# A change to a kernel

A Trainium2 kernel in raw Bass. Each change is traced through the code before it is run; then its result is given, and at the end why.

## The inputs

From the reference program:

~~~python
kernel_name = 'mk_prb_d1_jaxref_r8_b80a78'
~~~

The reference program's inputs, by name, type and shape:

~~~text
L0_attn_x: float32 [2, 2048, 128]
L0_attn_W_spin: float32 [128, 128]
L0_attn_b_spin: float32 [128]
L0_attn_W_global: float32 [128, 128]
L0_attn_W_J: float32 [128, 128]
L0_attn_beta: float32 [1]
L0_ffn_Wg: float32 [16, 128]
L0_ffn_bg: float32 [16]
L0_ffn_Wgu: float32 [16, 128, 256]
L0_ffn_bgu: float32 [16, 256]
L0_ffn_Wd: float32 [16, 128, 128]
L0_ffn_bd: float32 [16, 128]
~~~

## The kernel

This version passes the check below. Parts that the changes do not touch are left out, as marked.

~~~python
from contextlib import ExitStack
import concourse.bass as bass
from concourse import mybir
F32 = mybir.dt.float32
F32R = mybir.dt.float32r
BF16 = mybir.dt.bfloat16
U32 = mybir.dt.uint32
I32 = mybir.dt.int32
ALU = mybir.AluOpType
ACT = mybir.ActivationFunctionType
AX = mybir.AxisListType
P = 128
EPS = 1e-5
LIMIT = 7.0
ALPHA = 1.702
def build(nc, x, W_spin, b_spin, W_global, W_J, beta, Wg, bg, Wgu, bgu, Wd, bd, out):
    NB, N, D = x.shape
    NE, _, F2 = Wgu.shape
    F = F2 // 2
    assert D == P and F == P and N % 512 == 0
    TB = N // P
    NT = NB * TB
    CB = TB // 4
    NCH = NT // 4
    NP = TB // 2
    NSLOT_TILES = 2 * NT + NE
    NG = NSLOT_TILES // 4
    WC = F2 + D
    SCALE = 1.0 / float(D) ** 0.5
    BIG = 3.0e38
    ROUTED_BY = 3
    SCATTER_STEP = 6
    assert NSLOT_TILES % 8 == 0 and NB == 2 and NE * NT == 512
    x_v = x.rearrange("b (p t) d -> b p t d", p=P)
    out_v = out.rearrange("b (p t) d -> b p t d", p=P)
    slots_x = nc.dram_tensor("slots_x", [NSLOT_TILES * P, D], F32, kind="Internal").ap()
    slots_y = nc.dram_tensor("slots_y", [NSLOT_TILES * P, D], F32, kind="Internal").ap()
    part = nc.dram_tensor("part", [P, TB, D], F32, kind="Internal").ap()
    bias_parts = nc.dram_tensor("bias_parts", [2, NE, WC], F32, kind="Internal").ap()
    slots_x_v = slots_x.rearrange("(s p) d -> p s d", p=P)
    slots_y_v = slots_y.rearrange("(s p) d -> p s d", p=P)
    with ExitStack() as ctx:
        def sb(name, shape, dt=F32):
            return ctx.enter_context(nc.sbuf_tensor(name, shape, dt))
        def ps(name, shape):
            return ctx.enter_context(nc.psum_tensor(name, shape, F32))
        def sem(name):
            return ctx.enter_context(nc.semaphore(name))
        xn = sb("xn", [P, NT, D])
        sTh, sTl = sb("sTh", [P, N], F32R), sb("sTl", [P, N], F32R)
        sh, sl = sb("sh", [P, TB, D], F32R), sb("sl", [P, TB, D], F32R)
        prob = sb("prob", [P, 2, N])
        pTh, pTl = sb("pTh", [P, TB, 2 * P], F32R), sb("pTl", [P, TB, 2 * P], F32R)
        wh, wl = sb("wh", [P, NE, WC], F32R), sb("wl", [P, NE, WC], F32R)
        wb = sb("wb", [P, NE, WC], F32R)
        eTh, eTl = sb("eTh", [P, 2 * P], F32R), sb("eTl", [P, 2 * P], F32R)
        oT = sb("oT", [P, 2 * P])
        gu_sb = sb("gu_sb", [P, 2, 2, 512])
        th = sb("th", [P, 512])
        xy = sb("xy", [P, 4, 4, D])
        sg = sb("sg", [P, 2, D])
        xb = sb("xb", [P, 2, D])
        rb = sb("rb", [P, 2, D])
        ident = sb("ident", [P, P])
        identr = sb("identr", [P, P], F32R)
        onesr = sb("onesr", [P, P], F32R)
        tri = sb("tri", [P, P], BF16)
        onesb = sb("onesb", [P, P], BF16)
        wspTh, wspTl = sb("wspTh", [P, P], F32R), sb("wspTl", [P, P], F32R)
        wjTh, wjTl = sb("wjTh", [P, P], F32R), sb("wjTl", [P, P], F32R)
        wglT = sb("wglT", [P, P])
        wgT2 = sb("wgT2", [P, 2 * NE], F32R)
        wgTh, wgTl = wgT2[:, 0:NE], wgT2[:, NE:2 * NE]
        gb = sb("gb", [P, D])
        bspin = sb("bspin", [P, 1])
        betac = sb("betac", [P, 1])
        bgr = sb("bgr", [P, NE])
        stats = sb("stats", [P, NT, 6])
        mv = sb("mv", [P, NT, 2])
        rstd = sb("rstd", [P, NT])
        shift = sb("shift", [P, NT])
        epsc = sb("epsc", [P, 1])
        msum = sb("msum", [P, CB + 1])
        mx4 = sb("mx4", [P, 2, 4])
        nmax = sb("nmax", [P, 2])
        dn = sb("dn", [P, NT, 4])
        den = sb("den", [P, 2])
        rden = sb("rden", [P, 2])
        iot = sb("iot", [P, NSLOT_TILES], I32)
        w12 = sb("w12", [P, 2, NT])
        posu = sb("posu", [P, 2, NT], U32)
        ends = sb("ends", [P, NE])
        count_of = sb("count_of", [1, NSLOT_TILES])
        eid = sb("eid", [1, NSLOT_TILES], I32)
        pTh_flat, pTl_flat = (w[:].rearrange("p a b -> p (a b)") for w in (pTh, pTl))
        def part_slot(k):
            return tuple(w[:, 512 * k:512 * k + 512].rearrange("p (a b) -> p a b", a=4) for w in (pTh_flat, pTl_flat))
        xT = [part_slot(k) for k in range(4)]
        gT = [part_slot(2), part_slot(3)]
        b_hl = tuple(w[0:NE, 2048:2048 + WC] for w in (pTh_flat, pTl_flat))
        xb_last = gu_sb[:, 0, 0].rearrange("p (a d) -> p a d", a=4)[:, 0:2]
        rb_last = gu_sb[:, 0, 0].rearrange("p (a d) -> p a d", a=4)[:, 2:4]
        mk = rb[:].rearrange("p a b -> p (a b)").rearrange("p (k t) -> p k t", t=NT)
        bufs = [gu_sb[:, a, c] for a in range(2) for c in range(2)]
        bufs += [xy[:, a].rearrange("p b d -> p (b d)") for a in range(4)]
        LOGIT, KEY, OH1, OH2, TOT, INC = (w.rearrange("p (t e) -> p t e", t=NT) for w in bufs[0:6])
        MASK = bufs[6].rearrange("p (e t) -> p e t", e=NE)
        small = bufs[7][:, 0:6 * NE].rearrange("p (k e) -> p k e", e=NE)
        rev, j128 = bufs[7][:, 6 * NE:7 * NE], bufs[7][:, 7 * NE:7 * NE + NT]
        w4_st = gu_sb[:, 0].rearrange("p a n -> p (a n)")[:, 0:4 * P].rearrange("p (a n) -> p a n", a=4)
        b_st = gu_sb[0:NE, 1].rearrange("p a n -> p (a n)")[:, 0:WC]
        b_ad = th[0:NE, 0:WC]
        S = ps("S", [P, 4, 512])
        T = ps("T", [P, 2, 512])
        O = ps("O", [P, 512])
        M = ps("M", [P, 512])
        def spin_bank(c):
            return (M[:], S[:, 0], S[:, 1], O[:])[c]
        ld_x = [sem(f"ld_x{c}") for c in range(NCH)]
        ld_w, ld_b = sem("ld_w"), sem("ld_b")
        ld_gu, ld_d = sem("ld_gu"), sem("ld_d")
        consts = sem("consts")
        route_consts = sem("route_consts")
        zeroed = sem("zeroed")
        dchain = sem("dchain")
        rstd_in, rstd_mid = sem("rstd_in"), sem("rstd_mid")
        rstd_ready = sem("rstd_ready")
        xn_ready = [sem("xn_ready0"), sem("xn_ready1")]
        wt_turned, wt_hi, wt_done = sem("wt_turned"), sem("wt_hi"), sem("wt_done")
        t_fill, t_hi, t_lo = sem("t_fill"), sem("t_hi"), sem("t_lo")
        m_fill, m_hi, m_lo = sem("m_fill"), sem("m_hi"), sem("m_lo")
        xT_used = sem("xT_used")
        log_done = sem("log_done")
        mean_ready, g_done, g_ready = sem("mean_ready"), sem("g_done"), sem("g_ready")
        dlt, exp_dlt = sem("dlt"), sem("exp_dlt")
        eid_ready = sem("eid_ready")
        log_out = sem("log_out")
        oh_ready, rank_fill, rank_out, routed = sem("oh_ready"), sem("rank_fill"), sem("rank_out"), sem("routed")
        w_hi, w_lo = sem("w_hi"), sem("w_lo")
        b_adj, b_hi, b_lo = sem("b_adj"), sem("b_hi"), sem("b_lo")
        wb_clear, b_out, b_in = sem("wb_clear"), sem("b_out"), sem("b_in")
        score_done = sem("score_done")
        max4 = sem("max4")
        max_ready = sem("max_ready")
        exp_done = sem("exp_done")
        e_fill, e_hi, e_lo = sem("e_fill"), sem("e_hi"), sem("e_lo")
        pv_done, oT_ready, back_done = sem("pv_done"), sem("oT_ready"), sem("back_done")
        den_ready, pre_ready, tanh_ready = sem("den_ready"), sem("pre_ready"), sem("tanh_ready")
        sg_half, sg_ready = sem("sg_half"), sem("sg_ready")
        xb_in, xb_out, base_ready, fin_ready = sem("xb_in"), sem("xb_out"), sem("base_ready"), sem("fin_ready")
        rb_in, rb_out, rb_ready = sem("rb_in"), sem("rb_out"), sem("rb_ready")
        gat_last = sem("gat_last")
        last_in = sem("last_in")
        scat = sem("scat")
        gat_a, gat_b = sem("gat_a"), sem("gat_b")
        ffn_half = sem("ffn_half")
        xg_in = [sem("xg_in0"), sem("xg_in1")]
        y_out = [sem("y_out0"), sem("y_out1")]
        gu_done, gate_ready, up_ready, au_ready = sem("gu_done"), sem("gate_ready"), sem("up_ready"), sem("au_ready")
        th_ready, ga_ready, y_done, y_ready = sem("th_ready"), sem("ga_ready"), sem("y_done"), sem("y_ready")
        T_PRO = [0, 0]
        n = NCH + CB
        T_ATT = [n, 0]
        n += 4 * TB
        T_PRO[1] = n
        n += 2 * CB
        T_MOE = n
        n += 2 * NG
        T_ATT[1] = n
        M_PRO = [0, CB]
        def rows_fill(g):
            return T_MOE + (g if isinstance(g, int) and g < 2 else 2 * g - 2)
        def gated_fill(g):
            if isinstance(g, int) and g >= NG - 2:
                return T_MOE + g + NG
            return T_MOE + 2 * g + 3
        def bc(ap, shape, at):
            return ap.unsqueeze(at).broadcast_to(shape)
        block = ctx.enter_context(nc.Block())
        @block.sync
        def _(sp):
            with nc.allow_non_contiguous_dma(reason="small vectors"):
                def load_x(c):
                    b, t = c // CB, 4 * (c % CB)
                    sp.dma_start(xn[:, 4 * c:4 * c + 4], x_v[b][:, t:t + 4]).then_inc(ld_x[c], 16)
                load_x(0)
                load_x(1)
                sp.dma_start(w4_st[:, 0], W_spin).then_inc(ld_w, 16)
                sp.dma_start(w4_st[:, 1], W_J).then_inc(ld_w, 16)
                sp.dma_start(w4_st[:, 2], W_global).then_inc(ld_w, 16)
                sp.dma_start(w4_st[0:NE, 3], Wg).then_inc(ld_w, 16)
                sp.dma_start(bspin[:], b_spin.unsqueeze(1)).then_inc(ld_w, 16)
                sp.dma_start(betac[:], beta.partition_broadcast(P)).then_inc(ld_w, 16)
                sp.dma_start(bgr[:], bg.partition_broadcast(P)).then_inc(ld_w, 16)
                load_x(2)
                load_x(3)
                sp.dma_start(b_st[:, 0:F2], bgu).then_inc(ld_b, 16)
                sp.dma_start(b_st[:, F2:WC], bd).then_inc(ld_b, 16)
                for c in range(CB, NCH):
                    load_x(c)
                sp.dma_start(wl[:, :, F2:WC].bitcast(F32), Wd.rearrange("e k n -> k e n")).then_inc(ld_d, 16)
                sp.dma_start(wl[:, :, 0:F2].bitcast(F32), Wgu.rearrange("e k n -> k e n")).then_inc(ld_gu, 16)
                sp.wait_ge(consts, 2)
                sp.dma_start(
                    slots_x.rearrange("(p r) d -> p (r d)", p=P).rearrange("p (a n) -> p a n", n=2 * D),
                    bc(xb[:].rearrange("p a d -> p (a d)"), [P, NSLOT_TILES // 2, 2 * D], 1)).then_inc(zeroed, 16)
                sp.wait_ge(b_hi, 1)
                sp.dma_start(bias_parts[0], b_hl[0].bitcast(F32)).then_inc(b_out, 16)
                sp.wait_ge(b_lo, 1)
                sp.dma_start(bias_parts[1], b_hl[1].bitcast(F32)).then_inc(b_out, 16)
                sp.wait_ge(b_out, 32)
                sp.wait_ge(wb_clear, 1)
                sp.dma_start(wb[0:2].bitcast(F32), bias_parts).then_inc(b_in, 16)
                sp.wait_ge(zeroed, 16)
                for k in range(NP):
                    if k:
                        sp.wait_ge(xb_out, k * 16)
                    sp.dma_start(xb[:], x_v[0][:, 2 * k:2 * k + 2]).then_inc(xb_in, 16)
                    sp.wait_ge(fin_ready, k + 1)
                    sp.dma_start(part[:, 2 * k:2 * k + 2], xb[:]).then_inc(xb_out, 16)
                sp.wait_ge(scat, 16 * 2 * NT)
                for u in range(2):
                    sp.dma_start(xy[:, u], slots_x_v[:, 4 * u:4 * u + 4]).then_inc(xg_in[u], 16)
                for g in range(NG + 2):
                    if g + 2 < NG:
                        sp.wait_ge(t_fill, rows_fill(g) + 1)
                        sp.dma_start(xy[:, g % 2], slots_x_v[:, 4 * g + 8:4 * g + 12]).then_inc(xg_in[g % 2], 16)
                    if g >= 2:
                        sp.wait_ge(y_ready, g - 1)
                        sp.dma_start(slots_y_v[:, 4 * g - 8:4 * g - 4], xy[:, 2 + g % 2]).then_inc(y_out[g % 2], 16)
                sp.wait_ge(y_ready, NG)
                sp.dma_start(xb_last, x_v[1][:, TB - 2:TB]).then_inc(last_in, 16)
                sp.wait_ge(xb_out, NP * 16)
                sp.dma_start(rb_last, part[:, TB - 2:TB]).then_inc(last_in, 16)
                for k in range(NP):
                    last = k == NP - 1
                    if not last:
                        sp.wait_ge(xb_out, k * 16 + NP * 16)
                        sp.dma_start(xb[:], x_v[1][:, 2 * k:2 * k + 2]).then_inc(xb_in, 16)
                        if k:
                            sp.wait_ge(rb_out, k * 16)
                        sp.dma_start(rb[:], part[:, 2 * k:2 * k + 2]).then_inc(rb_in, 16)
                    sp.wait_ge(rb_ready, k + 1)
                    sp.dma_start(out_v[0][:, 2 * k:2 * k + 2], rb_last if last else rb[:]).then_inc(rb_out, 16)
                    sp.wait_ge(fin_ready, k + 1 + NP)
                    sp.dma_start(out_v[1][:, 2 * k:2 * k + 2], xb_last if last else xb[:]).then_inc(xb_out, 16)
                sp.wait_ge(xb_out, 2 * NP * 16)
                sp.wait_ge(rb_out, NP * 16)
        @block.gpsimd
        def _(pool):
            nc.gpsimd.memset(xb[:], 0.0).then_inc(consts, 1)
            nc.gpsimd.memset(ident[:], 0.0).then_inc(consts, 1)
            nc.gpsimd.memset(tri[:], 1.0).then_inc(consts, 1)
            nc.gpsimd.memset(onesb[:], 1.0).then_inc(consts, 1)
            nc.gpsimd.iota(iot[:], [[1, NSLOT_TILES]], base=0, channel_multiplier=0).then_inc(consts, 1)
            nc.gpsimd.memset(epsc[:], EPS).then_inc(consts, 1)
            nc.gpsimd.memset(onesr[:].bitcast(F32), 1.0).then_inc(consts, 1)
            pool.wait_ge(consts, 7)
            nc.gpsimd.affine_select(out=ident[:], in_=ident[:], compare_op=ALU.not_equal, fill=1.0, base=0,
                                    pattern=[[-1, P]], channel_multiplier=1).then_inc(consts, 1)
            nc.gpsimd.affine_select(out=tri[:], in_=tri[:], compare_op=ALU.is_gt, fill=0.0, base=0,
                                    pattern=[[1, P]], channel_multiplier=-1).then_inc(consts, 1)
            nc.gpsimd.memset(MASK, 1.0).then_inc(route_consts, 1)
            nc.gpsimd.tensor_scalar(rev, iot[:, 0:NE], -1.0, float(NE), ALU.mult, ALU.add).then_inc(route_consts, 1)
            nc.gpsimd.tensor_scalar(j128, iot[:, 0:NT], float(P), None, ALU.mult).then_inc(route_consts, 1)
            pool.wait_ge(route_consts, 1)
            nc.gpsimd.memset(MASK[:, :, 0:1], 0.0).then_inc(route_consts, 1)
            nc.gpsimd.memset(wb[:].bitcast(F32), 0.0).then_inc(wb_clear, 1)
            pool.wait_ge(ld_d, 16)
            pool.wait_ge(ld_gu, 16)
            def cut_weights(k):
                part = slice(k * NE // 4, (k + 1) * NE // 4)
                nc.gpsimd.tensor_copy(wh[:, part], wl[:, part].bitcast(F32)).then_inc(w_hi, 1)
                pool.wait_ge(w_hi, k + 1)
                nc.gpsimd.tensor_tensor(wl[:, part], wl[:, part].bitcast(F32), wh[:, part].bitcast(F32),
                                        ALU.subtract).then_inc(w_lo, 1)
            def fin(g):
                pool.wait_ge(tanh_ready, g + 1)
                if g < NP:
                    pool.wait_ge(xb_in, 16 * (g + 1))
                else:
                    pool.wait_ge(base_ready, g + 1 - NP)
                total = xb_last if g == 2 * NP - 1 else xb[:]
                nc.gpsimd.tensor_tensor(total, total, sg[:], ALU.add).then_inc(fin_ready, 1)
            def sg_step(g):
                k = g % NP
                if g:
                    pool.wait_ge(fin_ready, g)
                if k == 0:
                    pool.wait_ge(t_lo, T_PRO[g // NP] + (NCH + CB if g == 0 else 2 * CB))
                    pool.wait_ge(g_ready, g // NP + 1)
                nc.gpsimd.tensor_tensor(sg[:], sh[:, 2 * k:2 * k + 2].bitcast(F32), sl[:, 2 * k:2 * k + 2].bitcast(F32),
                                        ALU.add).then_inc(sg_half, 1)
                pool.wait_ge(sg_half, g + 1)
                nc.gpsimd.tensor_tensor(sg[:], sg[:], bc(gb[:], [P, 2, D], 1), ALU.add).then_inc(sg_ready, 1)
            def scatter(first, last):
                for t in range(first, last):
                    for c in range(2):
                        pool.indirect_dma_start(slots_x, bass.IndirectOffsetOnAxis(ap=posu[:, c, t:t + 1], axis=0),
                                                xn[:, t], None).then_inc(scat, 16)
            for k in range(NP):
                if k:
                    fin(k - 1)
                sg_step(k)
                if k < 4:
                    cut_weights(k)
                if k == ROUTED_BY:
                    pool.wait_ge(zeroed, 16)
                    pool.wait_ge(routed, 1)
                if k >= ROUTED_BY:
                    scatter(SCATTER_STEP * (k - ROUTED_BY), SCATTER_STEP * (k - ROUTED_BY + 1))
            fin(NP - 1)
            scatter(SCATTER_STEP * (NP - ROUTED_BY), NT)
            with pool.Fori(0, NG // 2) as j:
                for u in range(2):
                    pool.wait_ge(up_ready, 2 * j + u + 1)
                    pool.wait_ge(gate_ready, 2 * j + u + 1)
                    nc.gpsimd.tensor_tensor(gu_sb[:, u, 1], gu_sb[:, u, 1], gu_sb[:, u, 0], ALU.mult).then_inc(au_ready, 1)
            pool.wait_ge(y_out[0], 16 * (NG // 2))
            pool.wait_ge(y_out[1], 16 * (NG // 2))
            def gather(side, t, c, done):
                pool.indirect_dma_start(xy[:, side, 2 * (t % 2) + c], None, slots_y,
                                        bass.IndirectOffsetOnAxis(ap=posu[:, c, t:t + 1], axis=0)).then_inc(done, 16)
            for k in range(NP):
                if k:
                    fin(NP + k - 1)
                sg_step(NP + k)
                if k < NP - 1:
                    for side, (done, t0) in enumerate(((gat_a, 2 * k), (gat_b, TB + 2 * k))):
                        if k:
                            pool.wait_ge(rb_ready if side == 0 else base_ready, k)
                        for t in range(2):
                            for c in range(2):
                                gather(side, t0 + t, c, done)
                if NP - 5 <= k < NP - 1:
                    t = k - (NP - 5)
                    for c in range(2):
                        gather(2 + t // 2, (t // 2) * TB + TB - 2 + t % 2, c, gat_last)
            fin(2 * NP - 1)
        @block.tensor
        def _(pe):
            def three(o, ah, al, bh, bl, start=True, stop=True):
                nc.tensor.matmul(o, ah, bh, start=start, stop=False)
                nc.tensor.matmul(o, ah, bl, start=False, stop=False)
                return nc.tensor.matmul(o, al, bh, start=False, stop=stop)
            def t_free(n):
                if not isinstance(n, int) or n >= 2:
                    pe.wait_ge(t_lo, n - 1)
            def turn(n, tile, parity, ready=None):
                t_free(n)
                for a in range(4):
                    m = nc.tensor.transpose(T[:, parity, a * P:(a + 1) * P], tile(a), ident[:])
                m.then_inc(t_fill, 1)
            def keep_warm(n):
                for _ in range(n):
                    nc.tensor.matmul(O[:, 0:P], onesb[:], tri[:], start=True, stop=True)
            pe.wait_ge(consts, 9)
            keep_warm(40)
            pe.wait_ge(ld_w, 112)
            for a in range(3):
                nc.tensor.transpose(S[:, 0, a * P:(a + 1) * P], w4_st[:, a], ident[:])
            nc.tensor.transpose(S[:, 0, 3 * P:3 * P + NE], w4_st[0:NE, 3], ident[0:NE, 0:NE]).then_inc(wt_turned, 1)
            def spin(c):
                xh, xl = xT[c % 4]
                three(spin_bank(c), wspTh[:], wspTl[:], flat(xh), flat(xl)).then_inc(m_fill, 1)
            def flat(ap):
                return ap.rearrange("p a b -> p (a b)")
            def turn_tokens(b, c, n):
                pe.wait_ge(xn_ready[b], c + 1)
                turn(n, lambda a: xn[:, b * TB + 4 * c + a], n % 2)
            def energy(i):
                lo, hi = sTl[:, bass.ds(i * 2 * P, 2 * P)], sTh[:, bass.ds(i * 2 * P, 2 * P)]
                three(M[:, 0:2 * P], wjTh[:], wjTl[:], hi, lo).then_inc(e_fill, 1)
            turn_tokens(0, 0, 0)
            keep_warm(0)
            turn_tokens(0, 1, 1)
            keep_warm(0)
            pe.wait_ge(wt_done, 1)
            for c in range(NCH):
                keep_warm(0)
                pe.wait_ge(t_lo, c + 1)
                if c < CB:
                    spin(c)
                if c + 2 < NCH:
                    turn_tokens((c + 2) // CB, (c + 2) % CB, c + 2)
                if c == CB:
                    pe.wait_ge(m_lo, CB)
                    energy(0)
                xh, xl = xT[c % 4]
                for a in range(4):
                    o = S[:, 2:4].rearrange("p b n -> p (b n)")[:, (4 * c + a) * 2 * NE:(4 * c + a + 1) * 2 * NE]
                    nc.tensor.matmul(o, xh[:, a], wgT2[:], start=True, stop=False)
                    m = nc.tensor.matmul(o[:, 0:NE], xl[:, a], wgT2[:, 0:NE], start=False, stop=True)
                m.then_inc(log_done, 1)
            def s_rows(b, n0):
                for c in range(CB):
                    n = n0 + c
                    t_free(n)
                    pe.wait_ge(m_lo, M_PRO[b] + c + 1)
                    for a in range(4):
                        o = T[:, n % 2, a * P:(a + 1) * P]
                        nc.tensor.matmul(o, sTh[:, (4 * c + a) * P:(4 * c + a + 1) * P], identr[:], start=True, stop=False)
                        m = nc.tensor.matmul(o, sTl[:, (4 * c + a) * P:(4 * c + a + 1) * P], identr[:], start=False, stop=True)
                    m.then_inc(t_fill, 1)
            def global_row(b):
                pe.wait_ge(mean_ready, b + 1)
                nc.tensor.matmul(O[:, 0:D], mean_bc, wglT[:], start=True, stop=True).then_inc(g_done, 1)
            mean_bc = oT[:, 0:P]
            ohb = th[:].bitcast(BF16)[:, 0:NT * NE]
            def count_pairs(k):
                if k == 0:
                    pe.wait_ge(oh_ready, 1)
                nc.tensor.matmul(M[:], (onesb, tri)[k][:], ohb, start=True, stop=True).then_inc(rank_fill, 1)
            def score(q, half, j):
                if not (isinstance(q, int) and q == 0):
                    pe.wait_ge(exp_done, 4 * q - 4 + j + 1)
                e_h, e_l = eTh[:, half * P:(half + 1) * P], eTl[:, half * P:(half + 1) * P]
                three(S[:, j], e_h, e_l, sTh[:, 512 * j:512 * j + 512],
                      sTl[:, 512 * j:512 * j + 512]).then_inc(score_done, 1)
            def turn_prob(q, half, n, j):
                t_free(n + j)
                pe.wait_ge(exp_done, 4 * q + j + 1)
                for a in range(4):
                    m = nc.tensor.transpose(T[:, j % 2, a * P:(a + 1) * P],
                                            prob[:, half, (4 * j + a) * P:(4 * j + a + 1) * P], ident[:])
                m.then_inc(t_fill, 1)
            def stage(q, half, n, first=0):
                for j in range(first, 4):
                    turn_prob(q, half, n, j)
                    score(q + 1, 1 - half, j)
            def values(n, first, last):
                for t in range(first, last):
                    if t % 4 == 0:
                        pe.wait_ge(t_lo, n + 4 + t // 4 + 1)
                    m = three(O[:, 0:2 * P], sh[:, t], sl[:, t], pTh[:, t], pTl[:, t], start=t == 0, stop=t == TB - 1)
                if last == TB:
                    m.then_inc(pv_done, 1)
            def turn_back(g):
                pe.wait_ge(oT_ready, g + 1)
                nc.tensor.transpose(O[:, 2 * P:3 * P], oT[:, 0:P], ident[:])
                nc.tensor.transpose(O[:, 3 * P:4 * P], oT[:, P:2 * P], ident[:]).then_inc(back_done, 1)
            def attention(b):
                q0, g0, n0 = b * TB, b * NP, T_ATT[b]
                if b == 0:
                    pe.wait_ge(e_lo, 1)
                    score(q0, 0, 0)
                    score(q0, 0, 1)
                    pe.wait_ge(log_out, 2)
                    score(q0, 0, 2)
                    score(q0, 0, 3)
                    s_rows(0, NCH)
                    global_row(0)
                stage(q0, 0, n0)
                energy(1)
                turn_prob(q0 + 1, 1, n0 + 4, 0)
                pe.wait_ge(e_lo, g0 + 2)
                score(q0 + 2, 0, 0)
                pe.wait_ge(g_ready, b + 1)
                def pair(i, last=False):
                    stage(q0 + 2 * i + 1, 1, n0 + 8 * i + 4, first=1)
                    if b == 0 and isinstance(i, int) and i == 2:
                        count_pairs(1)
                    values(n0 + 8 * i, 0, 8)
                    if b == 0 and isinstance(i, int) and i == 1:
                        count_pairs(0)
                    values(n0 + 8 * i, 8, TB - 4)
                    stage(q0 + 2 * i + 2, 0, n0 + 8 * i + 8)
                    if b == 0 and isinstance(i, int) and i in (1, 2):
                        pe.wait_ge(rank_out, i)
                    if not last:
                        energy(i + 2)
                    values(n0 + 8 * i, TB - 4, TB)
                    turn_prob(q0 + 2 * i + 3, 1, n0 + 8 * i + 12, 0)
                    if not last:
                        pe.wait_ge(e_lo, g0 + i + 3)
                        score(q0 + 2 * i + 4, 0, 0)
                    turn_back(g0 + i)
                straight = 3 if b == 0 else 0
                for i in range(straight):
                    pair(i)
                with pe.Fori(straight, NP - 2) as i:
                    pair(i)
                pair(NP - 2, last=True)
                i = NP - 1
                for j in range(1, 4):
                    turn_prob(q0 + 2 * i + 1, 1, n0 + 8 * i + 4, j)
                values(n0 + 8 * i, 0, TB)
                turn_back(g0 + i)
            attention(0)
            pe.wait_ge(exp_done, 4 * TB)
            pe.wait_ge(pre_ready, NP)
            turn_tokens(1, 0, T_PRO[1])
            turn_tokens(1, 1, T_PRO[1] + 1)
            for c in range(CB):
                pe.wait_ge(t_lo, T_PRO[1] + c + 1)
                spin(c)
                if c + 2 < CB:
                    turn_tokens(1, c + 2, T_PRO[1] + c + 2)
            pe.wait_ge(m_lo, 2 * CB)
            energy(0)
            s_rows(1, T_PRO[1] + CB)
            global_row(1)
            wh2, wl2, wb2 = (w[:].rearrange("p e n -> p (e n)") for w in (wh, wl, wb))
            def experts_of(g):
                _, columns = nc.values_load_multi_w_load_instructions(
                    eid[0:1, bass.ds(4 * g, 4)], engines=(mybir.EngineType.PE,), min_val=0, max_val=(NE - 1) * WC,
                    skip_runtime_bounds_check_because="the chip's own list of experts")
                return columns
            def turn_slots(g, u, bank, count):
                pe.wait_ge(xg_in[u], count)
                for a in range(4):
                    m = nc.tensor.transpose(T[:, bank, a * P:(a + 1) * P], xy[:, u, a], ident[:])
                m.then_inc(t_fill, 1)
            def gate_up(g, u):
                xh, xl = xT[u]
                for a, e in enumerate(experts_of(g)):
                    o = S[:, 2 * u + a // 2, (a % 2) * F2:(a % 2 + 1) * F2]
                    cols = bass.ds(e, F2)
                    nc.tensor.matmul(o, onesr[:], wb2[:, cols], start=True, stop=False)
                    m = three(o, xh[:, a], xl[:, a], wh2[:, cols], wl2[:, cols], start=False)
                m.then_inc(gu_done, 1)
            def turn_gated(g, u, bank):
                pe.wait_ge(ga_ready, g + 1)
                for a in range(4):
                    m = nc.tensor.transpose(T[:, bank, a * P:(a + 1) * P], gu_sb[:, u, 1, a * P:(a + 1) * P], ident[:])
                m.then_inc(t_fill, 1)
            def down(g, u):
                gh, gl = gT[u]
                for a, e in enumerate(experts_of(g)):
                    cols = bass.ds(e + F2, D)
                    o = (O, M)[u][:, a * P:(a + 1) * P]
                    nc.tensor.matmul(o, onesr[:], wb2[:, cols], start=True, stop=False)
                    m = three(o, gh[:, a], gl[:, a], wh2[:, cols], wl2[:, cols], start=False)
                m.then_inc(y_done, 1)
            def expert_step(g, u, count, rows=True, results=True):
                pe.wait_ge(t_lo, rows_fill(g) + 1)
                if rows:
                    turn_slots(g + 1, 1 - u, 0, count)
                gate_up(g, u)
                turn_gated(g - 1, 1 - u, 1 if rows else 0)
                if results:
                    down(g - 2, u)
            pe.wait_ge(w_lo, 4)
            pe.wait_ge(b_in, 16)
            pe.wait_ge(eid_ready, 1)
            pe.wait_ge(g_ready, 2)
            pe.wait_ge(t_lo, T_MOE)
            turn_slots(0, 0, 0, 16)
            turn_slots(1, 1, 1, 16)
            pe.wait_ge(t_lo, rows_fill(0) + 1)
            gate_up(0, 0)
            expert_step(1, 1, 32, results=False)
            expert_step(2, 0, 32)
            expert_step(3, 1, 48)
            with pe.Fori(2, NG // 2 - 1) as j:
                expert_step(2 * j, 0, 16 * (j + 1))
                expert_step(2 * j + 1, 1, 16 * (j + 2))
            expert_step(NG - 2, 0, 16 * (NG // 2))
            expert_step(NG - 1, 1, 0, rows=False)
            pe.wait_ge(up_ready, NG - 1)
            score(TB, 0, 0)
            score(TB, 0, 1)
            pe.wait_ge(t_lo, gated_fill(NG - 2) + 1)
            down(NG - 2, 0)
            turn_gated(NG - 1, 1, 1)
            pe.wait_ge(up_ready, NG)
            score(TB, 0, 2)
            score(TB, 0, 3)
            pe.wait_ge(t_lo, gated_fill(NG - 1) + 1)
            down(NG - 1, 1)
            pe.wait_ge(y_ready, NG)
            attention(1)
        @block.scalar
        def _(act):
            def hi(n, parity, dst, src=None):
                act.wait_ge(t_fill, n + 1)
                nc.scalar.activation(dst, T[:, parity].rearrange("p (a b) -> p a b", a=4), ACT.Copy).then_inc(t_hi, 1)
            act.wait_ge(consts, 9)
            nc.scalar.activation(identr[:], ident[:], ACT.Copy).then_inc(wt_hi, 1)
            def deviation(c):
                act.wait_ge(rstd_in, c + 1)
                nc.scalar.activation(rstd[:, 4 * c:4 * c + 4], mv[:, 4 * c:4 * c + 4, 1], ACT.Sqrt,
                                     bias=epsc[:]).then_inc(rstd_mid, 1)
            def normalise(c):
                act.wait_ge(rstd_ready, c + 1)
                for t in range(4 * c, 4 * c + 4):
                    ins = nc.scalar.activation(xn[:, t], xn[:, t], ACT.Identity, bias=shift[:, t:t + 1],
                                               scale=rstd[:, t:t + 1])
                ins.then_inc(xn_ready[0], 1)
            deviation(0)
            deviation(1)
            normalise(0)
            deviation(2)
            normalise(1)
            act.wait_ge(wt_turned, 1)
            nc.scalar.activation(wspTh[:], S[:, 0, 0:P], ACT.Copy).then_inc(wt_hi, 1)
            nc.scalar.activation(wjTh[:], S[:, 0, P:2 * P], ACT.Copy).then_inc(wt_hi, 1)
            nc.scalar.activation(wglT[:], S[:, 0, 2 * P:3 * P], ACT.Copy).then_inc(wt_hi, 1)
            nc.scalar.activation(wgTh, S[:, 0, 3 * P:3 * P + NE], ACT.Copy).then_inc(wt_hi, 1)
            def spin_hi(b, c):
                act.wait_ge(m_fill, M_PRO[b] + c + 1)
                nc.scalar.activation(sTh[:, 512 * c:512 * c + 512], spin_bank(c), ACT.Identity, bias=bspin[:],
                                     accum_out=msum[:, c:c + 1]).then_inc(m_hi, 1)
            def tokens_hi(c, n):
                if 4 <= n < NCH:
                    act.wait_ge(log_done, n - 3)
                hi(n, n % 2, xT[c % 4][0])
            def rows_of_s(b, n0):
                for c in range(CB):
                    hi(n0 + c, c % 2, sh[:, 4 * c:4 * c + 4])
            def energy_hi(g):
                act.wait_ge(e_fill, g + 1)
                nc.scalar.activation(eTh[:], M[:, 0:2 * P], ACT.Copy, scale=SCALE).then_inc(e_hi, 1)
            tokens_hi(0, 0)
            deviation(3)
            normalise(2)
            tokens_hi(1, 1)
            normalise(3)
            for c in range(NCH):
                if c < CB:
                    spin_hi(0, c)
                if c + 2 < NCH:
                    tokens_hi(c + 2, c + 2)
                if c < CB:
                    deviation(CB + c)
                if c == CB:
                    energy_hi(0)
                if c == 1:
                    act.wait_ge(b_adj, 1)
                    nc.scalar.activation(b_hl[0], b_ad, ACT.Copy).then_inc(b_hi, 1)
            def expo(q, half, j):
                nc.scalar.activation(prob[:, half, 512 * j:512 * j + 512], S[:, j], ACT.Exp, bias=nmax[:, half:half + 1],
                                     accum_out=dn2[:, bass.ds(4 * q + j, 1)]).then_inc(exp_done, 1)
            def prob_hi(n, half, j):
                hi(n + j, j % 2, pTh[:, 4 * j:4 * j + 4, half * P:(half + 1) * P])
            def stage(q, half, n):
                for j in range(3):
                    expo(q, half, j + 1)
                    prob_hi(n, half, j)
                prob_hi(n, half, 3)
            dn2 = dn[:].rearrange("p t j -> p (t j)")
            def tanh_step(g):
                act.wait_ge(pre_ready, g + 1)
                nc.scalar.activation(sg[:], sg[:], ACT.Tanh, scale=betac[:]).then_inc(tanh_ready, 1)
            def attention(b):
                q0, g0, n0 = b * TB, b * NP, T_ATT[b]
                if b == 0:
                    act.wait_ge(log_done, NCH)
                    act.wait_ge(b_out, 32)
                if b == 0:
                    rows_of_s(0, NCH)
                    global_copy(0)
                act.wait_ge(max_ready, q0 + 1)
                expo(q0, 0, 0)
                stage(q0, 0, n0)
                energy_hi(g0 + 1)
                act.wait_ge(max_ready, q0 + 2)
                expo(q0 + 1, 1, 0)
                def pair(i, first=False, last=False):
                    stage(q0 + 2 * i + 1, 1, n0 + 8 * i + 4)
                    if not first:
                        tanh_step(g0 + i - 1)
                    act.wait_ge(max_ready, q0 + 2 * i + 3)
                    for j in range(4):
                        expo(q0 + 2 * i + 2, 0, j)
                    if b == 0 and isinstance(i, int) and i == 1:
                        act.wait_ge(dlt, 1)
                        nc.scalar.activation(mk[:, 5], mk[:, 4], ACT.Exp).then_inc(exp_dlt, 1)
                    for j in range(3):
                        prob_hi(n0 + 8 * i + 8, 0, j)
                    if not last:
                        energy_hi(g0 + i + 2)
                    act.wait_ge(max_ready, q0 + 2 * i + 4)
                    expo(q0 + 2 * i + 3, 1, 0)
                    act.wait_ge(pv_done, g0 + i + 1)
                    prob_hi(n0 + 8 * i + 8, 0, 3)
                straight = 2 if b == 0 else 1
                for i in range(straight):
                    pair(i, first=i == 0)
                with act.Fori(straight, NP - 2) as i:
                    pair(i)
# ... lines 682 to 686 left out
            def global_copy(b):
                act.wait_ge(g_done, b + 1)
                nc.scalar.activation(gb[:], O[:, 0:D], ACT.Copy).then_inc(g_ready, 1)
# ... lines 690 to 700 left out
            def rows_hi(n, bank, g, u):
                if not (isinstance(g, int) and g < 2):
                    act.wait_ge(gu_done, g - 1)
                hi(n, bank, xT[u][0])
            def gated_hi(n, bank, g, u):
                if not (isinstance(g, int) and g < 2):
                    act.wait_ge(y_done, g - 1)
                hi(n, bank, gT[u][0])
            def sigmoid_half(g, u):
                act.wait_ge(gate_ready, g + 1)
                if not (isinstance(g, int) and g == 0):
                    act.wait_ge(ga_ready, g)
                nc.scalar.activation(th[:], gu_sb[:, u, 0], ACT.Tanh, scale=ALPHA).then_inc(th_ready, 1)
            def y_copy(g, u, stored):
                act.wait_ge(y_done, g + 1)
                if not (isinstance(stored, int) and stored == 0):
                    act.wait_ge(y_out[u], stored)
                nc.scalar.activation(xy[:, 2 + u], (O, M)[u][:].rearrange("p (a d) -> p a d", a=4),
                                     ACT.Copy).then_inc(y_ready, 1)
# ... lines 720 to 722 left out
            def expert_step(g, u, stored, rows=True, results=True):
                if rows:
                    rows_hi(T_MOE + 2 * g, 0, g + 1, 1 - u)
                gated_hi(T_MOE + 2 * g + (1 if rows else 0), 1 if rows else 0, g - 1, 1 - u)
                sigmoid_half(g, u)
                if results:
                    y_copy(g - 2, u, stored)
# ... lines 730 to 742 left out
        def _(dve):
            v = nc.vector
            count = [0]
            def link(ins):
                count[0] += 1
                ins.then_inc(dchain, 1)
                dve.wait_ge(dchain, count[0])
            def lo(n, parity, dst, high):
                dve.wait_ge(t_hi, n + 1)
                v.tensor_tensor(dst, T[:, parity].rearrange("p (a b) -> p a b", a=4), high.bitcast(F32),
                                ALU.subtract).then_inc(t_lo, 1)
            def spin_lo(b, c):
                dve.wait_ge(m_hi, M_PRO[b] + c + 1)
                v.scalar_tensor_tensor(out=sTl[:, 512 * c:512 * c + 512], in0=spin_bank(c), scalar=bspin[:],
                                       in1=sTh[:, 512 * c:512 * c + 512].bitcast(F32), op0=ALU.add,
                                       op1=ALU.subtract).then_inc(m_lo, 1)
            def mean_step(b):
                dve.wait_ge(m_hi, M_PRO[b] + CB)
                link(v.tensor_reduce(msum[:, CB:CB + 1], msum[:, 0:CB], AX.X, ALU.add))
                link(v.tensor_scalar(msum[:, CB:CB + 1], msum[:, CB:CB + 1], 1.0 / N, None, ALU.mult))
                v.tensor_scalar(oT[:, 0:P], ident[:], 0.0, msum[:, CB:CB + 1], ALU.mult, ALU.add).then_inc(mean_ready, 1)
            def moments(c):
                dve.wait_ge(ld_x[c], 16)
                for t in range(4 * c, 4 * c + 4):
                    ins = v.bn_stats(stats[:, t], xn[:, t])
                link(ins)
                for t in range(4 * c, 4 * c + 4):
                    ins = v.bn_aggr(mv[:, t], stats[:, t])
                ins.then_inc(rstd_in, 1)
            def inverse(c):
                dve.wait_ge(rstd_mid, c + 1)
                r = rstd[:, 4 * c:4 * c + 4]
                link(v.reciprocal(r, r))
                v.scalar_tensor_tensor(out=shift[:, 4 * c:4 * c + 4], in0=mv[:, 4 * c:4 * c + 4, 0], scalar=-1.0, in1=r,
                                       op0=ALU.mult, op1=ALU.mult).then_inc(rstd_ready, 1)
            def normalise(c):
                dve.wait_ge(rstd_mid, c + 1)
                r = rstd[:, 4 * c:4 * c + 4]
                link(v.reciprocal(r, r))
                for t in range(4 * c, 4 * c + 4):
                    ins = v.tensor_scalar(xn[:, t], xn[:, t], mv[:, t, 0:1], rstd[:, t:t + 1], ALU.subtract, ALU.mult)
                ins.then_inc(xn_ready[1], 1)
# ... lines 785 to 795 left out
            def tokens_lo(c, n):
                lo(n, n % 2, xT[c % 4][1], xT[c % 4][0])
            def rows_of_s(b, n0):
                for c in range(CB):
                    lo(n0 + c, c % 2, sl[:, 4 * c:4 * c + 4], sh[:, 4 * c:4 * c + 4])
            def energy_lo(g):
                dve.wait_ge(e_hi, g + 1)
                v.scalar_tensor_tensor(out=eTl[:], in0=M[:, 0:2 * P], scalar=SCALE, in1=eTh[:].bitcast(F32),
                                       op0=ALU.mult, op1=ALU.subtract).then_inc(e_lo, 1)
            def of_batch(w, b):
                return w[:, b * TB:(b + 1) * TB]
            def copy_logits(b):
                dve.wait_ge(log_done, (b + 1) * CB)
                dve.wait_ge(ld_w, 112)
                parts = S[:, 2 + b].rearrange("p (t k e) -> p t k e", k=2, e=NE)
                L = of_batch(LOGIT, b)
                link(v.tensor_tensor(L, parts[:, :, 0], bc(bgr[:], [P, TB, NE], 1), ALU.add))
                v.tensor_tensor(L, L, parts[:, :, 1], ALU.add).then_inc(log_out, 1)
            def best(L, K, top, place):
                sh3 = list(L.shape)
                link(v.tensor_reduce(top, L, AX.X, ALU.max))
                link(v.tensor_tensor(K, L, bc(top, sh3, 2), ALU.is_equal))
                link(v.tensor_tensor(K, K, bc(rev, sh3, 1), ALU.mult))
                link(v.tensor_reduce(place, K, AX.X, ALU.max))
            def first_choice(b):
                dve.wait_ge(log_out, b + 1)
                dve.wait_ge(route_consts, 4)
                place = of_batch(mk[:, 1], b)
                best(of_batch(LOGIT, b), of_batch(KEY, b), of_batch(mk[:, 0], b), place)
                link(v.tensor_tensor(of_batch(OH1, b), of_batch(KEY, b), bc(place, [P, TB, NE], 2), ALU.is_equal))
            def second_choice():
                link(v.scalar_tensor_tensor(out=LOGIT, in0=OH1, scalar=-BIG, in1=LOGIT, op0=ALU.mult, op1=ALU.add))
                best(LOGIT, KEY, mk[:, 2], mk[:, 3])
# ... lines 829 to 856 left out
            def choices():
                v.tensor_tensor(mk[:, 4], mk[:, 2], mk[:, 0], ALU.subtract).then_inc(dlt, 1)
                link(v.tensor_tensor(OH2, KEY, bc(mk[:, 3], [P, NT, NE], 2), ALU.is_equal))
                v.tensor_tensor(th[:].bitcast(BF16)[:, 0:NT * NE].rearrange("p (t e) -> p t e", t=NT), OH1, OH2,
                                ALU.add).then_inc(oh_ready, 1)
                dve.wait_ge(rank_fill, 1)
                v.tensor_copy(TOT_E, M[:].rearrange("p (t e) -> p e t", t=NT)).then_inc(rank_out, 1)
            flat = [P, NE, NT]
            by_expert = "p (e t) -> p e t"
            TOT_F, INC_F = bufs[4], bufs[5]
            TOT_E, INC_E, KEY_E = (w.rearrange(by_expert, e=NE) for w in (bufs[4], bufs[5], bufs[1]))
            def expert_starts():
                dve.wait_ge(rank_out, 1)
                link(v.tensor_tensor_scan(INC_F, bufs[6], TOT_F, 0.0, ALU.mult, ALU.add))
                link(v.tensor_copy(small[:, 0], INC_E[:, :, NT - 1]))
                link(v.tensor_tensor(KEY_E, bc(small[:, 0], flat, 2), bc(j128, flat, 1), ALU.is_gt))
                link(v.tensor_reduce(small[:, 1], KEY_E, AX.X, ALU.add))
                link(v.memset(small[:, 2], 1.0))
                link(v.tensor_tensor_scan(ends[:], small[:, 2], small[:, 1], 0.0, ALU.mult, ALU.add))
                link(v.tensor_tensor(small[:, 4], ends[:], small[:, 1], ALU.subtract))
                link(v.tensor_scalar(small[:, 5], small[:, 4], float(P), None, ALU.mult))
                dve.wait_ge(rank_fill, 2)
                v.tensor_copy(LOGIT, M[:].rearrange("p (t e) -> p t e", t=NT)).then_inc(rank_out, 1)
            def slots():
                dve.wait_ge(rank_out, 2)
                link(v.tensor_tensor(INC_E, INC_E, TOT_E, ALU.subtract))
                link(v.tensor_tensor(INC_E, INC_E, bc(small[:, 5], flat, 2), ALU.add))
                link(v.tensor_tensor(LOGIT, LOGIT, INC_E.rearrange("p e t -> p t e"), ALU.add))
                for c, oh in enumerate((OH1, OH2)):
                    link(v.tensor_tensor(KEY, oh, LOGIT, ALU.mult))
                    link(v.tensor_reduce(mk[:, 6], KEY, AX.X, ALU.add))
                    if c == 0:
                        link(v.tensor_copy(posu[:, c], mk[:, 6]))
                v.tensor_copy(posu[:, 1], mk[:, 6]).then_inc(routed, 1)
            def list_experts():
                size = [1, NSLOT_TILES, NE - 1]
                at_or_after = xy[0:1].rearrange("p a b d -> p (a b d)")[:, 0:NSLOT_TILES * (NE - 1)].rearrange(
                    "p (t e) -> p t e", e=NE - 1)
                link(v.tensor_tensor(at_or_after, bc(iot[0:1, :], size, 2), bc(ends[0:1, 0:NE - 1], size, 1), ALU.is_ge))
                link(v.tensor_reduce(count_of[:], at_or_after, AX.X, ALU.add))
                v.tensor_scalar(eid[:], count_of[:], float(WC), None, ALU.mult).then_inc(eid_ready, 1)
            def shares():
                dve.wait_ge(exp_dlt, 1)
                link(v.tensor_scalar(mk[:, 7], mk[:, 5], 1.0, None, ALU.add))
                link(v.reciprocal(w12[:, 0], mk[:, 7]))
                link(v.tensor_tensor(w12[:, 1], w12[:, 0], mk[:, 5], ALU.mult))
                list_experts()
            def bank_max(q, half, j):
                dve.wait_ge(score_done, 4 * q + j + 1)
                return v.tensor_reduce(mx4[:, half, j:j + 1], S[:, j], AX.X, ALU.max)
            def tile_max(q, half):
                dve.wait_ge(max4, q + 1)
                v.tensor_reduce(nmax[:, half:half + 1], mx4[:, half], AX.X, ALU.max, negate=True).then_inc(max_ready, 1)
            def prob_lo(n, half, j):
                cols = slice(half * P, (half + 1) * P)
                lo(n + j, j % 2, pTl[:, 4 * j:4 * j + 4, cols], pTh[:, 4 * j:4 * j + 4, cols])
            def stage(q, half, n):
                for j in range(2):
                    prob_lo(n, half, j)
                    bank_max(q + 1, 1 - half, j)
                bank_max(q + 1, 1 - half, 2)
                bank_max(q + 1, 1 - half, 3).then_inc(max4, 1)
                tile_max(q + 1, 1 - half)
                prob_lo(n, half, 2)
            def out_T(g):
                dve.wait_ge(pv_done, g + 1)
                v.tensor_copy(oT[:], O[:, 0:2 * P]).then_inc(oT_ready, 1)
            def combine(g, q):
                dve.wait_ge(exp_done, 4 * q + 8)
                v.tensor_reduce(den[:], dn[:, bass.ds(q, 2)], AX.X, ALU.add).then_inc(den_ready, 1)
                dve.wait_ge(den_ready, 2 * g + 1)
                v.reciprocal(rden[:], den[:]).then_inc(den_ready, 1)
                dve.wait_ge(den_ready, 2 * g + 2)
                dve.wait_ge(back_done, g + 1)
                dve.wait_ge(sg_ready, g + 1)
                for a in range(2):
                    ins = v.scalar_tensor_tensor(out=sg[:, a], in0=O[:, (2 + a) * P:(3 + a) * P], scalar=rden[:, a:a + 1],
                                                 in1=sg[:, a], op0=ALU.mult, op1=ALU.add)
                ins.then_inc(pre_ready, 1)
            def add_experts(dst, side, t, k, half_base, done):
                for c in range(2):
                    for a in range(2):
                        ins = v.scalar_tensor_tensor(out=dst[:, a], in0=xy[:, side, 2 * a + c],
                                                     scalar=w12[:, c, bass.ds(t + a, 1)], in1=dst[:, a],
                                                     op0=ALU.mult, op1=ALU.add)
                    if c == 0:
                        ins.then_inc(ffn_half, 1)
                        dve.wait_ge(ffn_half, 2 * k + half_base + 1)
                ins.then_inc(done, 1)
            def base(b, i):
                if b == 0:
                    return
                last = isinstance(i, int) and i == NP - 1
                if last:
# ... lines 951 to 1014 left out
            def gate_up(g, u):
                dve.wait_ge(gu_done, g + 1)
                t3 = S[:, 2 * u:2 * u + 2].rearrange("p b (a f s) -> p (b a) f s", a=2, s=2)
                gate, up = (gu_sb[:, u, s].rearrange("p (a f) -> p a f", a=4) for s in range(2))
                v.tensor_scalar(gate, t3[:, :, :, 0], LIMIT, 0.5, ALU.min, ALU.mult).then_inc(gate_ready, 1)
                v.tensor_scalar(up, t3[:, :, :, 1], 1.0 - LIMIT, 1.0 + LIMIT, ALU.max, ALU.min).then_inc(up_ready, 1)
            def gated(g, u):
                dve.wait_ge(th_ready, g + 1)
                dve.wait_ge(au_ready, g + 1)
                v.scalar_tensor_tensor(out=gu_sb[:, u, 1], in0=th[:], scalar=1.0, in1=gu_sb[:, u, 1],
                                       op0=ALU.add, op1=ALU.mult).then_inc(ga_ready, 1)
            def rows_lo(n, bank, u):
                lo(n, bank, xT[u][1], xT[u][0])
            def gated_lo(n, bank, u):
                lo(n, bank, gT[u][1], gT[u][0])
            def expert_step(g, u, rows=True):
                if rows:
                    rows_lo(T_MOE + 2 * g, 0, 1 - u)
                gated(g - 1, 1 - u)
                gate_up(g, u)
                gated_lo(T_MOE + 2 * g + (1 if rows else 0), 1 if rows else 0, 1 - u)
# ... lines 1036 to 1052 left out
_INS = ["L0_attn_x", "L0_attn_W_spin", "L0_attn_b_spin", "L0_attn_W_global", "L0_attn_W_J", "L0_attn_beta",
        "L0_ffn_Wg", "L0_ffn_bg", "L0_ffn_Wgu", "L0_ffn_bgu", "L0_ffn_Wd", "L0_ffn_bd"]
def kernel(**inputs):
# ... lines 1056 to 1061 left out
    for name in _INS:
        a = _np.ascontiguousarray(inputs[name])
        arrays[f"in_{name}"] = a
        args.append(nc.dram_tensor(f"in_{name}", a.shape, _mybir.dt.from_np(a.dtype), kind="ExternalInput").ap())
    shape = inputs["L0_attn_x"].shape
    args.append(nc.dram_tensor("out_y", shape, _mybir.dt.float32, kind="ExternalOutput").ap())
    build(nc, *args)
    r = _run(nc, [arrays], core_ids=[0])
    return r.results[0]["out_y"]
~~~

## The check

Each version is built for the chip and then run in the instruction-level simulator with its race detector on. The run must end, and the outputs must be finite and agree with the reference within bounds. A version can fail by a data race, a semaphore race, a deadlock, NaN or inf, wrong values, a read of memory that it has not written, or a refusal by the build. The simulator fills memory that was never written with NaN and refuses most reads of bytes that still belong to an earlier tile.

## Change 1, to the kernel above

~~~diff
--- before.py
+++ after.py
@@ -372,12 +372,12 @@
                 lo, hi = sTl[:, bass.ds(i * 2 * P, 2 * P)], sTh[:, bass.ds(i * 2 * P, 2 * P)]
                 three(M[:, 0:2 * P], wjTh[:], wjTl[:], hi, lo).then_inc(e_fill, 1)
             turn_tokens(0, 0, 0)
-            keep_warm(0)
+            keep_warm(10)
             turn_tokens(0, 1, 1)
-            keep_warm(0)
+            keep_warm(10)
             pe.wait_ge(wt_done, 1)
             for c in range(NCH):
-                keep_warm(0)
+                keep_warm(6)
                 pe.wait_ge(t_lo, c + 1)
                 if c < CB:
                     spin(c)
~~~

### Trace

1. The hunks, in order.
   - After `turn_tokens(0, 0, 0)`, `keep_warm(0)` becomes `keep_warm(10)`.
   - After `turn_tokens(0, 1, 1)`, the same change.
   - At the top of `for c in range(NCH)`, `keep_warm(0)` becomes `keep_warm(6)`.
   - Each added instruction is `nc.tensor.matmul(O[:, 0:P], onesb[:], tri[:], start=True, stop=True)`. It reads two bf16 SBUF tiles and writes columns 0 to 127 of PSUM bank O. No semaphore is touched.

2. Operands. `onesb` and `tri` are written by the Pool memsets, and `tri` also by an `affine_select`. `pe.wait_ge(consts, 9)` stands before the existing `keep_warm(40)` and counts all nine increments (seven, then two). The 128x128 bf16 form is the one already issued 40 times. Legality and initialised bytes hold.

3. Counts. No `then_inc` is added, so `t_fill`, `m_fill` and `log_done` keep their values, and no new wait exists. Deadlock is not introduced.

4. Who else uses O during the prologue? `spin_bank(c)` returns `(M[:], S[:, 0], S[:, 1], O[:])[c]`, so `spin(3)` writes all 512 columns of O. Its readers are `spin_hi(0, 3)` on ScalarE and `spin_lo(0, 3)` on VectorE. `global_row` and `values` come later on the PE queue.

5. The two `keep_warm(10)` calls sit before the loop. The weight transposes go to `S[:, 0]` and the token transposes to T. O has no reader yet, and the only earlier writer is PE's own warm-up. The Trainium skill, in its TensorE page, says matmuls start and complete in program order, so these twenty are harmless.

6. Loop trips c = 0, 1, 2: six matmuls into O, then `spin(0)` to M, `spin(1)` to `S[:, 0]`, `spin(2)` to `S[:, 1]`. No reader of O is live. Trip c = 3: the six matmuls come before `spin(3)` on the same queue, and `spin(3)` starts its own group with `start=True`, overwriting O. These trips close.

7. Trip c = 4. Between `spin(3)` and the six new matmuls PE issues `turn_tokens(1, 1, 5)`, which waits for `xn_ready[1]` at 2 and `t_lo` at 4, then the logit matmuls of c = 3, which have no wait. Then `keep_warm(6)` writes `O[:, 0:P]`, ahead of `pe.wait_ge(t_lo, 5)`. Does anything before it prove that O was read?

8. `t_lo` at 4 was already met at the top of trip 3, before `spin(3)` existed, so it proves nothing. `xn_ready[1]` at 2 comes from VectorE's `normalise(5)`, which needs `rstd_mid` at 6. ScalarE supplies that with `deviation(CB + 1)` in its trip c = 1, two trips before `spin_hi(0, 3)`. So ScalarE's order gives no edge. VectorE's driver loop is in the lines left out, so the place of `normalise(5)` against `spin_lo(0, 3)` is not visible; the printed waits require no such order.

9. The wait that would cover the readers is `pe.wait_ge(m_lo, CB)`, under `if c == CB`. It stands after `keep_warm(6)` in the same trip, and was written to protect M before `energy(0)`. `m_lo` at 4 needs `spin_lo(0, 3)`, but the new writes are already issued. In the old code the first write to O after `spin(3)` was `global_row(0)`, behind this wait.

10. Timing by hand. `m_fill` at 4 fires when `spin(3)` completes. ScalarE must then read 512 columns, and only after `m_hi` does VectorE start its own 512-column read. PE meanwhile has four transposes and eight small matmuls before rewriting O. The VectorE read at least is very likely still to come or running. The PSUM page of the Trainium skill says a TensorE write and another engine's access to one bank and quadrant at once raise a collision error, and that the hardware does not arbitrate.

11. Consequence for values: `onesb.T @ tri` yields small integers in columns 0 to 127 of O. If `spin_lo` reads them, `sTl[:, 1536:1664]` holds that minus `sTh`, so high plus low no longer gives the spin. The unordered access precedes any output comparison.

12. Trips c = 5, 6, 7 come after `m_lo` reached 4, so O has been read by both engines. The next O writer is `global_row(0)` on PE itself, starting fresh. These close.

13. Weighing: the deciding access is `keep_warm(6)` in trip 4 against the reads of O by `spin_hi(0, 3)` and `spin_lo(0, 3)`, with the guard one step too late. Wrong values rank second, as they come later. The forecast is a race on PSUM bank O. What remains uncertain is only VectorE's unseen order.

Verdict before the run: it fails with a data race (chance of passing: 4 in 100).

### Result

The version failed with a data race.

~~~text
PsumBankConflict: PSUM bank conflict (core 0): PE WRITE(O) and the earlier Activation READ(O) both use PSUM bank 6, partitions 0-31, and nothing orders them: the earlier instruction is Activation instruction #38 and engine PE is only synchronized with Activation instructions through #36.
Prior Instruction I-3819 : ACT Activation wait:S[m_fill]>=4 out=[dt.float32r@sTh_set+1536:[[2048, 128], [1, 512]], dt.float32@msum_set+3:[[5, 128], [1, 1]]] in=[dt.float32@O_set:[[512, 128], [1, 512]], dt.float32@bspin_set:[[1, 128], [1, 1]], 1, 0] func=ActivationFunctionType.Identity  update:S[m_hi]++1
Current Instruction I-999 :  PE Matmult out=[dt.float32@O_set:[[512, 128], [1, 128]]] in=[dt.bfloat16@tri_set:[[128, 128], [1, 128]], dt.bfloat16@onesb_set:[[128, 128], [1, 128]]] start_tensor_calc=True stop_tensor_calc=True tile_size=(128, 128) tile_position=(0, 0) 
~~~

## Trying a fix

Steps 7 to 9 found it. I-3819, Activation #38, waits `m_fill`>=4 and reads all 512 columns of O: it is `spin_hi(0, 3)`. I-999 is a matmul of `keep_warm(6)` in trip 4. PE knows Activation only through #36, because `pe.wait_ge(m_lo, CB)` comes later in that trip.

~~~diff
--- before.py
+++ after.py
@@ -378,5 +378,6 @@
             pe.wait_ge(wt_done, 1)
             for c in range(NCH):
-                keep_warm(6)
+                if c != CB:
+                    keep_warm(6)
                 pe.wait_ge(t_lo, c + 1)
                 if c < CB:
@@ -386,4 +387,5 @@
                 if c == CB:
                     pe.wait_ge(m_lo, CB)
+                    keep_warm(6)
                     energy(0)
                 xh, xl = xT[c % 4]
~~~

In trip 4 the six matmuls now follow `m_lo` at 4, which `spin_lo(0, 3)` gives after waiting for `m_hi` at 4, so both reads of O precede them. Trips 0 to 3 write before `spin(3)`, and trips 5 to 7 follow the same wait. No wait or increment is added or moved, so no deadlock can come from the patch. What remains is some use of O in the left-out lines, which the old `global_row(0)` would probably have met too. Chance of passing: 95 in 100.

The patched version passed the check.

The run confirms that six matmuls placed behind the `m_lo` wait satisfy the race check; it was not a run on a chip. The patch cures the fault with no new wait: all the matmuls that change 1 added stay, 20 before the loop and six in every trip; only the six of trip 4 move. It gives up filling PE's wait for `t_lo` at 5 in that trip. The forecast's remark on left-out uses of O was a guess.

## Why change 1 failed

The rule that decides the case is in the message and in the PSUM page of the Trainium skill: two engines on one bank and quadrant must be ordered. Before the change `keep_warm(0)` issued nothing, and `global_row(0)` wrote O only behind the `m_lo` wait.

The page says overlap raises `PSUM_COLLISION` and gives readers wrong data, and the written bytes are among the ones read.

On a chip. The kernel can end with that error and wrong values; no run on a chip is shown, so whether the accesses overlap there is not known.

The trace in hindsight. Steps 7 to 9 decided it. One slip: step 11's "holds that minus `sTh`" drops `bspin`; the result would be the warm-up value plus `bspin` minus `sTh`. Step 8 left open, because VectorE's driver is not printed, whether `xn_ready[1]` carried an order. The message settles that it carried none past the ScalarE read. The VectorE read of step 10 is not named, but it is unordered too: `spin_lo(0, 3)` waits for the `m_hi` of that ScalarE read, so an order after it would have ordered PE after both. The wrong values ranked second would follow from the same race; in the patched version the six writes of trip 4 come after both reads.

To carry over. When filler matmuls are placed between real ones, find the last group that used their PSUM bank and check that PE has passed a wait showing every reader of that group has finished; a wait later in the same loop trip does not cover them.
